# A change to a kernel

A Trainium2 kernel in raw Bass. Each change is traced through the code before it is run; then its result is given, and at the end why.

## The inputs

From the reference program:

~~~python
kernel_name = 'mk_cond_seq_d2_seqx_r8_5b48ae'
~~~

The reference program's inputs, by name, type and shape:

~~~text
x: float32 [32, 128, 128]
cond_1024: float32 [32, 128]
mask_BxSxSx11_ik0: int32 [32, 128, 128, 11]
L0_cond_W_mod: float32 [128, 768]
L0_cond_b_mod: float32 [768]
L0_cond_W_qkv: float32 [128, 3072]
L0_cond_W_out: float32 [1024, 128]
L0_cond_b_out: float32 [128]
L0_cond_W1: float32 [128, 512]
L0_cond_b1: float32 [512]
L0_cond_W2: float32 [512, 128]
L0_cond_b2: float32 [128]
L1_cond_W_self: float32 [128, 256]
L1_cond_b_self: float32 [128]
L1_cond_w_bias: float32 [11]
L1_cond_b_bias: float32 []
L1_cond_Wq: float32 [2, 128, 128]
L1_cond_bq: float32 [2, 128]
L1_cond_Wk: float32 [2, 128, 128]
L1_cond_bk: float32 [2, 128]
L1_cond_Wout: float32 [2, 16, 8, 128]
L1_cond_bout: float32 [2, 128]
~~~

## The kernel

This version passes the check below. Parts that the changes do not touch are left out, as marked.

~~~python
import numpy as np
import concourse.bass as bass
from concourse import mybir
from contextlib import ExitStack
B, T, D = 32, 128, 128
PAIRS = B // 2
HEADS, DH = 16, 64
INNER = HEADS * DH
CHUNKS = INNER // 128
MLP = 512
MCH = MLP // 128
EPS = 1e-5
QSCALE = DH ** -0.5
NG = 20
# ... lines 15 to 20 left out
BM = 2 * NG
# ... lines 22 to 33 left out
        self.parts = parts
class Step:
    def __init__(self, half, par):
        self.half, self.par, self.n = half, par, half * 2 + par
def zero_wait(eng, s, value):
    if not isinstance(value, int) or value > 0:
        eng.wait_ge(s, value)
KEPT = 12
def setup_phase(nc, g, a, ctx):
    def sb(name, shape, dt=F32):
        return ctx.enter_context(nc.sbuf_tensor(name, shape, dt))
    def sem(name):
        return ctx.enter_context(nc.semaphore(name))
# ... lines 47 to 82 left out
    def sync(sp):
# ... lines 84 to 102 left out
        for dst, src in kept:
            sp.dma_start(dst, src).then_inc(g.kept_loaded, 16)
    def gpsimd(pool):
        pool.memset(g.ident[:], 0.0).then_inc(ident_steps, 1)
        pool.wait_ge(ident_steps, 1)
        pool.affine_select(out=g.ident[:], in_=g.ident[:], compare_op=ALU.not_equal, fill=1.0, base=0,
                           pattern=[[-1, 128]], channel_multiplier=1).then_inc(ident_steps, 1)
        small = [(b2T[:], a["b2T"]),
                 (b_gate[:], a["b_mod"][ROW_OF * 128:ROW_OF * 128 + 128].partition_broadcast(B)),
                 (b_out[:], a["b_out"].partition_broadcast(B))]
        for dst, src in small:
            pool.dma_start(dst, src).then_inc(small_loaded, 16)
# ... lines 115 to 119 left out
    def scalar(act):
        act.wait_ge(cond_loaded, 16)
        act.activation(sigT[:], cT[:], ACT.Exp, scale=-1.0).then_inc(sig_exp, 1)
        for n in ORDER:
            act.wait_ge(wqkv_loaded[n], 16)
            cols = slice(n * SPLIT, (n + 1) * SPLIT)
            act.activation(g.wq_hi[:, cols], w_raw[:, cols], ACT.Copy,
                           scale=QSCALE if n < 2 else 1.0).then_inc(hi_ready, 1)
        act.wait_ge(w1_loaded, 16)
        act.activation(g.w1_hi[:], w1_raw[:], ACT.Copy).then_inc(hi_ready, 1)
# ... lines 130 to 154 left out
    def split(dve, k):
        n = ORDER[k]
        cols = slice(n * SPLIT, (n + 1) * SPLIT)
        dve.wait_ge(hi_ready, k + 1)
        dve.scalar_tensor_tensor(out=g.wq_lo[:, cols], in0=w_raw[:, cols],
                                 scalar=QSCALE if n < 2 else 1.0,
                                 in1=g.wq_hi[:, cols].bitcast(F32),
                                 op0=ALU.mult, op1=ALU.subtract).then_inc(g.part_split[k], 1)
# ... lines 163 to 173 left out
    def tensor(pe):
        pe.wait_ge(ident_steps, 2)
        multiply_identity(pe, WARM)
        pe.wait_ge(silu_steps, 3)
        pe.wait_ge(wmod_loaded, 16)
        for n, j in enumerate(COL_OF):
            last = pe.matmul(col_ps[:, n, :], w_mod[:, j, :], siluT[:], start=True, stop=True)
        last.then_inc(cols_ready, 1)
# ... lines 182 to 195 left out
def edge_phase(nc, g, ctx):
    def sem(name):
        return ctx.enter_context(nc.semaphore(name))
    TS = T // PAIRS
# ... lines 200 to 214 left out
    def sums_of(i, which):
        at = bass.ds(i * TS, TS) if not isinstance(i, int) else slice(i * TS, i * TS + TS)
        return g.sums[:, which].rearrange("p (j t) -> p j t", j=CELLS // TS)[:, :, at]
    def load(sp, i):
# ... lines 219 to 221 left out
        for c in range(ROWCH):
            dst = raw[:, BM + c * TS:BM + c * TS + TS, :].rearrange("p t l -> p (t l)")
            rows = g.adj[8 * c:8 * c + 8, 0:MAIN, toks, :] if c < 4 else g.adj[:, MAIN:NG, toks, :]
            sp.dma_start(dst, rows.rearrange("b m t l -> b m (t l)")).then_inc(cells_loaded, 16)
    def cast(act, i):
        act.wait_ge(cells_loaded, i * (16 * LOADS) + 16 * LOADS)
        zero_wait(act, labels_summed, i)
        act.activation(val, raw, ACT.Copy).then_inc(cells_cast, 1)
    def sum_cells(dve, i):
        dve.wait_ge(cells_cast, i + 1)
        dve.reduce_sum(sums_of(i, 0), val.rearrange("p (j k) l -> p j k l", k=TS), AX.X).then_inc(cells_summed, 1)
    def weigh(pool, i):
# ... lines 234 to 236 left out
    def sum_labels(dve, i):
# ... lines 238 to 241 left out
    def turn_sums(pe):
        pe.wait_ge(labels_summed, PAIRS)
# ... lines 244 to 248 left out
    def make_bias(dve):
        first = slice(0, PAIRS * BM)
        dve.tensor_scalar(off, g.sums[:, 0, first], 0.0, NEG, ALU.is_le, ALU.mult).then_inc(off_made, 1)
# ... lines 252 to 255 left out
        dve.tensor_copy(g.sums[:, 0, first].rearrange("p (i j k) -> p i j k", i=PAIRS, k=TS),
                        off.rearrange("p (j i k) -> p i j k", i=PAIRS, k=TS)).then_inc(g.edges_made, 1)
    def make_turned_bias(dve):
        first = slice(0, PAIRS * BM)
# ... lines 260 to 264 left out
        for src, at in from_rows(g.bank[0]):
# ... lines 266 to 268 left out
        for src, at in from_rows(g.bank[1]):
# ... lines 270 to 273 left out
    return Programs(load=load, wait_raw_free=wait_raw_free, cast=cast, sum_cells=sum_cells, weigh=weigh, sum_labels=sum_labels,
                    turn_sums=turn_sums, make_bias=make_bias,
                    make_turned_bias=make_turned_bias)
def attention_phase(nc, g, ctx, setup, ffn, graph, edges):
    def sb(name, shape, dt=F32):
        return ctx.enter_context(nc.sbuf_tensor(name, shape, dt))
    def sem(name):
        return ctx.enter_context(nc.semaphore(name))
# ... lines 282 to 289 left out
    xhat = sb("xhat", [128, 2, D])
# ... lines 291 to 293 left out
    qk = g.wide[:].rearrange("p (c w b t) -> p c w b t", c=CHUNKS, w=2, b=2)
# ... lines 295 to 299 left out
    pT = sb("pT", [128, 8, T])
    oT = sb("oT", [128, 2, CHUNKS, T])
    x1 = sb("x1", [128, 2, D])
# ... lines 303 to 308 stand in the diff
    ln_stats_made = sem("ln_stats_made")
    ln_var_eps = sem("ln_var_eps")
    ln_const_set = sem("ln_const_set")
# ... lines 312 to 321 left out
    exp_done = sem("exp_done")
    rsum_ready = sem("rsum_ready")
    p_ready = sem("p_ready")
    turn_full = [sem(f"turn_full{n}") for n in range(2)]
    turn_saved = [sem(f"turn_saved{n}") for n in range(2)]
    V1, XT, OUT, QK0, QK1, V0 = ((14, 1), 2, 3, (4, 5, 6, 7), (8, 9, 11, 12), (10, 13))
    TASKS = 14
    def in_body(i, k):
        if i < 0:
            return k not in (V1[1], OUT)
        if i == PAIRS:
            return k == OUT
        return k == V1[1] or (i > 0 if k == OUT else i < PAIRS - 1)
    def task_count(i, k):
        if not isinstance(i, int):
# ... lines 337 to 339 left out
    def wait_saved(eng, i, k):
        eng.wait_ge(proj_saved[k % 2], task_count(i, k))
    def wait_bank(eng, i, k):
# ... lines 343 to 355 stand in the diff
        for dst, src in ((x_gb, g.x_p[i]), (gate, g.rows_p[i][:, 0, :].partition_broadcast(128)),
                         (gate_b, g.rows_p[i][:, 1, :].partition_broadcast(128))):
            eng.dma_start(dst[:], src).then_inc(residual_loaded, 16)
    def sync(sp):
        def body(i):
            if more(i, 2):
                sp.wait_ge(xhat_ready, i * 2 + 4)
                load_x(sp, i + 2)
            if more(i, -1):
                wait_saved(sp, i, OUT)
                sp.dma_start(g.x1_p[i - 1], x1[:]).then_inc(x1_stored, 16)
                load_residual(sp, i)
            if more(i, 1):
                edges.parts["wait_raw_free"](sp, i + 1)
                edges.parts["load"](sp, i + 1)
        setup.parts["load_condition"](sp)
        load_x(sp, 0)
        setup.sync(sp)
        sp.wait_ge(xhat_ready, 2)
        load_x(sp, 1)
        setup.parts["wait_rows"](sp)
        load_residual(sp, 0)
# ... lines 378 to 384 stand in the diff
            pool.tensor_tensor(x_gb[:], x_gb[:], gate_b[:], ALU.add).then_inc(x_gb_ready, 1)
        def rstd_of(i):
            pool.wait_ge(ln_stats_made, i * 4 + 4)
            pool.tensor_tensor(rstd[:], meanvar[:, :, 1], ln_const[:, 0], ALU.add).then_inc(ln_var_eps, 1)
            pool.wait_ge(ln_var_eps, i + 1)
            pool.tensor_tensor(rstd[:], rstd[:], ln_const[:, 1], ALU.pow).then_inc(ln_rstd_made, 1)
        def normalise(i, unit):
            par = unit % 2
            pool.wait_ge(rsum_ready, i * 4 + (unit + 1))
            for grp in range(2):
                heads = slice(4 * grp, 4 * grp + 4)
                pool.tensor_tensor(p[:, par, heads, :], p[:, par, heads, :],
                                   p_rsum[:, par, heads].unsqueeze(2).broadcast_to([128, 4, T]),
                                   ALU.mult).then_inc(p_ready, 1)
        def body(i):
# ... lines 400 to 404 left out
            if more(i, -1):
                pool.wait_ge(x1_stored, i * 16)
            add_bias(i)
            normalise(i, 3)
            if more(i, 2):
                rstd_of(i + 2)
            if more(i, 1):
                normalise(i, 4)
# ... lines 413 to 415 left out
        pool.wait_ge(ln_const_set, 2)
        rstd_of(0)
        setup.parts["split_keys"](pool)
# ... lines 419 to 426 stand in the diff
            pe.wait_ge(xhat_ready, i * 2 + 4)
            wait_bank(pe, i, XT)
            for b in range(2):
                last = pe.transpose(proj_ps[0][:, b * T:b * T + T], xhat[:, b, :], g.ident[:])
            last.then_inc(proj_full[0], 1)
        def project_qk(i, k, parts=(None, None)):
            c = (QK0 + QK1).index(k)
            wait_bank(pe, i, k)
            for which in range(2):
                dst = proj_ps[k % 2][:, which * 256:which * 256 + 256]
                cols = slice(which * INNER + c * 128, which * INNER + c * 128 + 128)
                if parts[which] is not None:
                    setup.parts["wait_high"](pe, parts[which] + 1)
                pe.matmul(dst, g.wq_hi[:, cols], xT_hi[:], start=True, stop=False)
                pe.matmul(dst, g.wq_hi[:, cols], xT_lo[:], start=False, stop=False)
                if parts[which] is not None:
                    pe.wait_ge(g.part_split[parts[which]], 1)
                last = pe.matmul(dst, g.wq_lo[:, cols], xT_hi[:], start=False, stop=True)
            last.then_inc(proj_full[k % 2], 1)
        def project_v(i, k, half, b):
            wait_bank(pe, i, k)
            cols = slice(2 * INNER + half * 512, 2 * INNER + half * 512 + 512)
            toks = slice(b * T, b * T + T)
            dst = proj_ps[k % 2]
            pe.matmul(dst, xT_hi[:, toks], g.wq_hi[:, cols], start=True, stop=False)
            pe.matmul(dst, xT_hi[:, toks], g.wq_lo[:, cols], start=False, stop=False)
            pe.matmul(dst, xT_lo[:, toks], g.wq_hi[:, cols], start=False,
                      stop=True).then_inc(proj_full[k % 2], 1)
        def scores(i, unit, qk_body, qk_tasks):
            par, half, b = unit % 2, unit // 2 % 2, unit % 2
            for k in qk_tasks[2:]:
                wait_saved(pe, qk_body, k)
            zero_wait(pe, exp_done, i * 32 + (unit - 1) * 8)
            for j in range(4):
                for e in range(2):
                    rows = slice(64 * e, 64 * e + 64)
                    c = 4 * half + j
                    last = pe.matmul(s_ps[par][:, e, j, :], qk[rows, c, 0, b, :], qk[rows, c, 1, b, :],
                                     start=True, stop=True)
            last.then_inc(scores_ready, 1)
        def turn_p(i, unit, grp):
            par = unit % 2
            pe.wait_ge(p_ready, i * 8 + (2 * unit + grp + 1))
            pe.wait_ge(turn_saved[grp], i * 8 + (2 * unit + 1) if grp == 0 else i * 4 + (unit + 1))
            for m in range(4):
                last = pe.transpose(t_ps[grp][:, m * T:m * T + T], p[:, par, 4 * grp + m, :], g.ident[:])
            last.then_inc(turn_full[grp], 1)
        def probs_v(i, unit):
            half, b = unit // 2, unit % 2
            if half:
                wait_saved(pe, i - 1 + b, V1[b])
            else:
                wait_saved(pe, i - 1, V0[b])
            pe.wait_ge(turn_saved[0], i * 8 + (2 * unit + 2))
            pe.wait_ge(turn_saved[1], i * 4 + (unit + 2))
            for j in range(4):
                for e in range(2):
                    head = 8 * half + 2 * j + e
                    last = pe.matmul(t_ps[0][64 * e:64 * e + 64, j * T:j * T + T],
                                     v[:, b, head * DH:head * DH + DH], pT[:, 2 * j + e, :],
                                     start=True, stop=True)
            last.then_inc(turn_full[0], 1)
        def project_out(i):
            wait_bank(pe, i, OUT)
# ... lines 491 to 498 stand in the diff
            last.then_inc(proj_full[1], 1)
        def body(i):
            nxt = more(i, 1)
            scores(i, 2, i - 1, QK1)
            turn_p(i, 0, 0)
            project_v(i, V1[1], 1, 1)
            turn_p(i, 0, 1)
            if nxt:
                turn_x(i)
            if more(i, -1):
                project_out(i)
            probs_v(i, 0)
            scores(i, 3, i - 1, QK1)
# ... lines 512 to 525 left out
            if nxt:
                project_qk(i, QK1[1])
                project_v(i, V0[0], 0, 0)
            probs_v(i, 2)
            if nxt:
                scores(i, 5, i, QK0)
            turn_p(i, 3, 0)
            if nxt:
                project_qk(i, QK1[2])
            turn_p(i, 3, 1)
            if nxt:
                project_qk(i, QK1[3])
# ... lines 538 to 543 stand in the diff
        pe.wait_ge(xT_split, 2)
        project_qk(-1, QK0[0], parts=(0, 1))
        for k in QK0[1:]:
            project_qk(-1, k)
        setup.parts["make_rows"](pe)
        project_qk(-1, QK1[0], parts=(2, 3))
        setup.parts["wait_columns"](pe)
        scores(0, 0, -1, QK0)
        project_qk(-1, QK1[1])
        pe.wait_ge(g.part_split[4], 1)
        project_v(-1, V0[0], 0, 0)
        pe.wait_ge(g.row_steps, 2)
        scores(0, 1, -1, QK0)
        project_qk(-1, QK1[2])
        project_qk(-1, QK1[3])
# ... lines 559 to 565 stand in the diff
            act.wait_ge(proj_full[k % 2], task_count(i, k))
            act.activation(dst, proj_ps[k % 2], ACT.Copy).then_inc(proj_saved[k % 2], 1)
        def save_qk(i, k):
            c = (QK0 + QK1).index(k)
            save(i, k, qk[:, c].rearrange("p w b t -> p (w b t)"))
        def save_v(i, k, half, b):
            save(i, k, v[:, b, half * 512:half * 512 + 512])
        def save_turned(i, unit):
            act.wait_ge(turn_full[1], i * 4 + (unit + 1))
            act.activation(pT[:, 4:8, :].rearrange("p m t -> p (m t)"), t_ps[1], ACT.Copy).then_inc(turn_saved[1], 1)
        def exps(i, unit, first, count):
            par = unit % 2
            if first == 0:
                act.wait_ge(max_ready, i * 4 + (unit + 1))
            for m in range(first, first + count):
                j, e = m // 2, m % 2
                act.activation(p[:, par, m, :], s_ps[par][:, e, j, :], ACT.Exp,
                               bias=neg_max[:, par, 4 * e + j:4 * e + j + 1],
                               accum_out=p_sum[:, par, m:m + 1]).then_inc(exp_done, 1)
        def body(i):
            nxt = more(i, 1)
# ... lines 587 to 598 left out
            exps(i, 3, 2, 2)
            if nxt:
                save_qk(i, QK0[3])
            exps(i, 3, 4, 4)
            if nxt:
                save_qk(i, QK1[0])
            save_turned(i, 2)
            if nxt:
                save_qk(i, QK1[1])
                exps(i, 4, 0, 4)
                save_v(i, V0[0], 0, 0)
# ... lines 610 to 623 stand in the diff
        exps(0, 0, 0, 8)
# ... lines 625 to 631 stand in the diff
            for b in range(2):
                dve.bn_stats(stats[:, b, :], x_in[:, b, :]).then_inc(ln_stats_made, 1)
        def ln_aggregate():
            for b in range(2):
                dve.bn_aggr(meanvar[:, b, :], stats[:, b, :]).then_inc(ln_stats_made, 1)
        def ln_apply(i):
            dve.wait_ge(ln_rstd_made, i + 1)
            for b in range(2):
                dve.tensor_scalar(xhat[:, b, :], x_in[:, b, :], meanvar[:, b, 0:1], rstd[:, b:b + 1],
                                  ALU.subtract, ALU.mult).then_inc(xhat_ready, 1)
        def modulate(i):
# ... lines 643 to 647 left out
            xT = proj_ps[0][:, 0:2 * T]
# ... lines 649 to 653 left out
            dve.tensor_copy(xT_hi[:], xT).then_inc(xT_split, 1)
            dve.wait_ge(xT_split, i * 2 + 3)
            dve.tensor_tensor(xT_lo[:], xT, xT_hi[:].bitcast(F32), ALU.subtract).then_inc(xT_split, 1)
        def row_max(i, unit):
            par = unit % 2
            dve.wait_ge(scores_ready, i * 4 + (unit + 1))
            dve.tensor_reduce(out=neg_max[:, par, :].rearrange("p (e j) -> p e j", e=2), in_=s_ps[par],
                              op=ALU.max, axis=AX.X, negate=True).then_inc(max_ready, 1)
        def invert_sums(i, unit):
            par = unit % 2
            dve.wait_ge(exp_done, i * 32 + (8 * unit + 8))
            dve.reciprocal(p_rsum[:, par, :], p_sum[:, par, :]).then_inc(rsum_ready, 1)
        def save_turned(i, unit):
            dve.wait_ge(turn_full[0], i * 8 + (2 * unit + 1))
            dve.tensor_copy(pT[:, 0:4, :].rearrange("p m t -> p (m t)"), t_ps[0]).then_inc(turn_saved[0], 1)
        def save_oT(i, unit):
            half, b = unit // 2, unit % 2
            dve.wait_ge(turn_full[0], i * 8 + (2 * unit + 2))
            dve.tensor_copy(oT[:, b, 4 * half:4 * half + 4, :].rearrange("p c t -> p (c t)"),
                            t_ps[0]).then_inc(turn_saved[0], 1)
        def residual(i):
            flat = lambda t: t[:].rearrange("p b f -> p (b f)")
            dve.wait_ge(x_gb_ready, i)
            dve.wait_ge(proj_full[1], task_count(i, OUT))
            out = proj_ps[1][:, 0:2 * D]
            dve.tensor_tensor(out, out, flat(gate), ALU.mult).then_inc(gated, 1)
            dve.wait_ge(gated, i)
            dve.tensor_tensor(flat(x1), out, flat(x_gb), ALU.add).then_inc(proj_saved[1], 1)
        def body(i):
            nxt, second_next = more(i, 1), more(i, 2)
# ... lines 684 to 693 left out
            save_turned(i, 1)
            edges.parts["sum_cells"](dve, i)
# ... lines 696 to 698 left out
            invert_sums(i, 3)
            if nxt:
                row_max(i, 4)
            if second_next:
                dve.wait_ge(ln_stats_made, i * 4 + 10)
            save_turned(i, 2)
            if second_next:
# ... lines 706 to 713 stand in the diff
            save_turned(i, 3)
# ... lines 715 to 720 stand in the diff
        def save_first(k, dst):
            dve.wait_ge(proj_full[k % 2], task_count(-1, k))
            dve.tensor_copy(dst, proj_ps[k % 2]).then_inc(proj_saved[k % 2], 1)
        part = setup.parts
        part["make_silu"](dve)
# ... lines 726 to 729 left out
        part["save_columns"](dve, slice(0, 2))
        part["wait_first_columns"](dve)
        modulate(-1)
        part["split"](dve, 0)
        part["save_columns"](dve, slice(2, 5))
        for k in range(2, 4):
            part["split"](dve, k)
        part["save_rows"](dve)
        part["split"](dve, 4)
        ln_moments(1)
        row_max(0, 0)
        dve.wait_ge(ln_stats_made, 6)
        ln_aggregate()
        save_first(V0[0], v[:, 0, 0:512])
        part["split"](dve, 5)
        row_max(0, 1)
        save_first(QK1[2], qk[:, (QK0 + QK1).index(QK1[2])].rearrange("p w b t -> p (w b t)"))
        invert_sums(0, 0)
# ... lines 748 to 757 stand in the diff
    return Programs(sync=sync, gpsimd=gpsimd, tensor=tensor, scalar=scalar, vector=vector,
                    store_last_x1=store_last_x1)
def step_from(s, k):
    return Step(s.half + (s.par + k) // 2, (s.par + k) % 2)
def more(s, k):
    return not isinstance(s.n, int) or 0 <= s.n + k < PAIRS
def at(s, n):
    return isinstance(s.n, int) and s.n == n
def ffn_phase(nc, g, ctx, graph, edges):
    def sb(name, shape, dt=F32):
        return ctx.enter_context(nc.sbuf_tensor(name, shape, dt))
    def sem(name):
        return ctx.enter_context(nc.semaphore(name))
# ... lines 771 to 780 left out
    xhat = sb("f_xhat", [128, 2, D])
    mod_cols = sb("f_mod_cols", [128, 2, 2, COLS])
    gate_cols = sb("f_gate_cols", [128, 2, 2, COLS])
    xT = sb("f_xT", [128, 2, T])
    xT_hi = sb("f_xT_hi", [128, 2 * T], F32R)
    xT_lo = sb("f_xT_lo", [128, 2 * T], F32R)
    hT = g.wide[:, 0:2 * MCH * 2 * T].rearrange("p (n c t) -> p n c t", n=2, c=MCH)
# ... lines 788 to 794 stand in the diff
    x2_stored = g.x2_stored
    stats_made = sem("f_stats_made")
    meanvar_made = sem("f_meanvar_made")
# ... lines 798 to 807 left out
    gelu_done = sem("f_gelu_done")
    out_full = sem("f_out_full")
    gated = sem("f_gated")
# ... lines 811 to 818 stand in the diff
            body(Step(r, 1))
        for n in range(PAIRS - 6, PAIRS + 2):
# ... lines 821 to 826 stand in the diff
        def body(s):
            if more(s, 4):
                sp.wait_ge(xhat_ready, step_from(s, 2).n * 2 + 2)
                if at(step_from(s, 4), PAIRS - 1):
                    sp.wait_ge(g.x1_stored, PAIRS * 16)
                load_x(step_from(s, 4))
        sp.wait_ge(g.x1_stored, 2 * 16)
        load_x(Step(0, 0))
        load_x(Step(0, 1))
# ... lines 836 to 843 stand in the diff
            pool.wait_ge(meanvar_made, s.n * 2 + 2)
            pool.tensor_tensor(rstd[:], meanvar[:, :, 1], ln_const[:, 0], ALU.add).then_inc(var_eps, 1)
            pool.wait_ge(var_eps, s.n + 1)
            pool.tensor_tensor(rstd[:], rstd[:], ln_const[:, 1], ALU.pow).then_inc(rstd_made, 1)
# ... lines 848 to 850 left out
        def body(s):
            if more(s, 2) and not at(s, -1):
                rstd_of(step_from(s, 2))
            if more(s, -2):
                store(step_from(s, -2))
                if more(s, 0):
# ... lines 857 to 879 stand in the diff
                pe.wait_ge(xT_split, s.n * 2 + 2)
            for c in range(first, first + 2):
                dst, cols = hid_ps[s.par][:, c, :], slice(c * 128, c * 128 + 128)
                pe.matmul(dst, g.w1_hi[:, cols], xT_hi[:], start=True, stop=False)
                pe.matmul(dst, g.w1_hi[:, cols], xT_lo[:], start=False, stop=False)
                last = pe.matmul(dst, g.w1_lo[:, cols], xT_hi[:], start=False, stop=True)
# ... lines 886 to 899 left out
        def body(s):
            if more(s, 0):
                hidden(s, 0)
            if more(s, 1):
                turn(step_from(s, 1))
            if more(s, 0):
                hidden(s, 2)
            if at(s, PAIRS):
                output(step_from(s, -1))
                turn_back(step_from(s, -2))
                return
            if more(s, -2):
# ... lines 912 to 917 stand in the diff
            pe.wait_ge(gelu_done, PAIRS * 4)
            edges.parts["turn_sums"](pe)
            graph.parts["features_first"](pe)
        run_bodies(pe, body, start_graph)
# ... lines 922 to 928 stand in the diff
                act.activation(hT[:, s.par, c, :], hid_ps[s.par][:, c, :], ACT.Gelu,
                               bias=g.b1T[:, c:c + 1]).then_inc(gelu_done, 1)
        def modulate(s):
            act.wait_ge(mod_cols_ready, s.n + 1)
# ... lines 933 to 939 stand in the diff
            act.wait_ge(gate_cols_ready, s.n + 1)
            act.wait_ge(out_full, s.n + 1)
            zero_wait(act, turned_back, s.n)
            for b in range(2):
                last = act.activation(gatedT[:, b, :], out_ps[s.par][:, b * T:b * T + T], ACT.Identity,
                                      scale=gate_cols[:, s.par, b, 4:5], bias=gate_cols[:, s.par, b, 5:6])
            last.then_inc(gated, 1)
        def body(s):
            if more(s, 0):
                gelu(s, 0)
            if more(s, 1):
                modulate(step_from(s, 1))
            if more(s, 0):
                gelu(s, 2)
            if at(s, PAIRS - 1):
# ... lines 955 to 960 stand in the diff
            dve.wait_ge(x_loaded[s.par], s.half * 16 + 16)
            for b in range(2):
                dve.bn_stats(stats[:, b, :], x_in[:, s.par, b, :]).then_inc(stats_made, 1)
# ... lines 964 to 967 left out
        def normalise(s):
            dve.wait_ge(rstd_made, s.n + 1)
            for b in range(2):
                dve.tensor_scalar(xhat[:, b, :], x_in[:, s.par, b, :], meanvar[:, b, 0:1], rstd[:, b:b + 1],
                                  ALU.subtract, ALU.mult).then_inc(xhat_ready, 1)
        def copy_cols(dst, s, ready):
            at = bass.ds(s.n * 2, 2) if not isinstance(s.n, int) else slice(2 * s.n, 2 * s.n + 2)
            dve.tensor_copy(dst[:, s.par], g.modT[:, at, :]).then_inc(ready, 1)
        def split(s):
            flat = xT[:].rearrange("p b t -> p (b t)")
            dve.wait_ge(modulated, s.n + 1)
            zero_wait(dve, hid_full, s.n * 2)
            dve.tensor_copy(xT_hi[:], flat).then_inc(xT_split, 1)
            dve.wait_ge(xT_split, s.n * 2 + 1)
            dve.tensor_tensor(xT_lo[:], flat, xT_hi[:].bitcast(F32), ALU.subtract).then_inc(xT_split, 1)
        def residual(s):
            flat = lambda t: t[:, s.par].rearrange("p b f -> p (b f)")
            dve.wait_ge(res_loaded[s.par], s.half * 16 + 16)
            zero_wait(dve, x2_stored[s.par], s.half * 16)
            dve.wait_ge(turned_back, s.n + 1)
            dve.tensor_tensor(flat(x2), back_ps, flat(x_res), ALU.add).then_inc(x2_ready, 1)
        def sum_rows(s):
            at = bass.ds(s.n * 2, 2) if not isinstance(s.n, int) else slice(2 * s.n, 2 * s.n + 2)
            dve.wait_ge(x2_ready, s.n + 1)
            dve.reduce_sum(g.row_sums[:, at], x2[:, s.par], AX.X).then_inc(g.rows_summed, 1)
        def body(s):
# ... lines 994 to 999 left out
            if more(s, -2):
                residual(step_from(s, -2))
            if more(s, 1):
                split(step_from(s, 1))
            if more(s, -2):
                sum_rows(step_from(s, -2))
            if more(s, 2):
                normalise(step_from(s, 2))
        if part == "moments":
            moments(Step(0, 0))
            return
        if part == "normalise":
            normalise(Step(0, 0))
# ... lines 1013 to 1021 stand in the diff
    def sb(name, shape, dt=F32):
        return ctx.enter_context(nc.sbuf_tensor(name, shape, dt))
    def sem(name):
        return ctx.enter_context(nc.semaphore(name))
    def sems(name):
        return [sem(f"{name}{n}") for n in range(2)]
    HC = 128 // NG
# ... lines 1029 to 1039 left out
    xT = sb("g_xT", [128, 2 * T])
# ... lines 1041 to 1080 left out
    exp_done = sem("g_exp_done")
# ... lines 1082 to 1090 left out
    def run_bodies(eng, body):
        for n in range(-1, 4):
            body(Step(n // 2, n % 2))
        with eng.Fori(2, PAIRS // 2 - 2) as r:
            body(Step(r, 0))
            body(Step(r, 1))
        for n in range(PAIRS - 4, PAIRS + 1):
            body(Step(n // 2, n % 2))
# ... lines 1099 to 1102 left out
    def bias_at(s, b):
        at = s.n * BM + b * NG
        return slice(at, at + NG) if isinstance(s.n, int) else bass.ds(at, NG)
    def mask_values(pool):
# ... lines 1107 to 1109 left out
        for c in range(GCH):
            heads = min(HC, GH - c * HC)
            part = v_mask[:, c * HC:c * HC + heads, :]
# ... lines 1113 to 1118 left out
    def set_constants(dve):
# ... lines 1120 to 1129 left out
    def sync(sp):
# ... lines 1131 to 1139 left out
        def body(s):
            if more(s, 4):
                done = step_from(s, 2)
                sp.wait_ge(self_saved, done.n + 1)
                load(step_from(s, 4))
            if more(s, -1):
                store(step_from(s, -1))
                if more(s, 1):
                    load_res(step_from(s, 1))
# ... lines 1149 to 1153 left out
        for n in range(2):
            sp.wait_ge(g.x2_stored[n], PAIRS // 2 * 16)
        body(first_step)
        run_bodies(sp, body)
        for n in range(2):
            sp.wait_ge(y_stored[n], PAIRS // 2 * 16)
# ... lines 1160 to 1178 left out
        def body(s):
            if more(s, -1):
                sum_outputs(step_from(s, -1))
            if more(s, 1):
                add_output_bias(step_from(s, 1))
            if more(s, 2):
                block_keys(step_from(s, 2), 0)
                block_keys(step_from(s, 2), 1)
# ... lines 1187 to 1189 left out
    def tensor(pe, part=None):
        def turn_x(s):
            pe.wait_ge(x_loaded[s.par], s.half * 16 + 16)
# ... lines 1193 to 1236 left out
        def turn_w(s, b):
            pe.wait_ge(exp_done, unit_count(s, b))
# ... lines 1239 to 1260 left out
        def body(s):
            here, nxt, second = more(s, 0), more(s, 1), more(s, 2)
# ... lines 1263 to 1297 left out
    def scalar(act, first=False):
        def save_xT(s):
            act.wait_ge(xT_full, s.n + 1)
            act.activation(xT[:], turns_ps[:, 0:2 * T], ACT.Copy).then_inc(xT_saved, 1)
# ... lines 1302 to 1306 left out
        def copy_keys(s):
            act.wait_ge(selfT_saved, s.n + 1)
            zero_wait(act, v_full, unit_count(step_from(s, -2), 1))
            act.activation(kvT6[:, s.par], selfT[:, :, 0:NG].unsqueeze(2).broadcast_to([128, 2, HC, NG]),
                           ACT.Copy).then_inc(kv6_ready, 1)
# ... lines 1312 to 1324 left out
        def weights(s, b):
            act.wait_ge(shifted, unit_count(s, b))
            flat = w[:, b].rearrange("p d h m -> p (d h m)")
            act.activation(flat, flat, ACT.Exp).then_inc(exp_done, 1)
        def save_wT(s, b):
            for d in range(2):
# ... lines 1331 to 1335 left out
                act.activation(wT[0:rest, d, full_rows, :], wT_ps[d][0:rest, full_rows * T:GCH * T],
                               ACT.Copy).then_inc(wT_saved[d], 1)
        def body(s):
            here, nxt, second = more(s, 0), more(s, 1), more(s, 2)
# ... lines 1340 to 1361 left out
    def vector(dve, first=False):
        def find_nonzero(s):
            at = bass.ds(s.n * 2, 2) if not isinstance(s.n, int) else slice(2 * s.n, 2 * s.n + 2)
            dve.wait_ge(g.rows_summed, s.n + 1)
            dve.tensor_scalar(nonzero[:], g.row_sums[:, at], 0.0, None, ALU.not_equal).then_inc(nonzero_ready, 1)
        def save_self(s):
            dve.wait_ge(nonzero_ready, s.n + 1)
            dve.wait_ge(q_row_loaded[s.par], s.half * 16 + 16)
# ... lines 1370 to 1376 left out
        def save_v(s, b):
            dve.wait_ge(v_full, unit_count(s, b))
            dve.tensor_tensor(v_block[:, s.par, b, :, :, 0:GD], v_ps,
                              v_mask[:].unsqueeze(1).broadcast_to([KC, 2, GH, GD]), ALU.mult).then_inc(v_saved, 1)
        def add_bias(s, b):
            dve.wait_ge(aff_full, unit_count(s, b))
            dve.tensor_tensor(aff_ps[b], aff_ps[b],
                              g.sums[:, :, bias_at(s, b)].unsqueeze(2)
                              .broadcast_to([128, 2, GH, NG]),
                              ALU.add).then_inc(biased, 1)
        by_head = lambda t: t.rearrange("p (d h) -> p d h", d=2)
        def row_max(s, b):
            dve.wait_ge(biased, unit_count(s, b))
            dve.reduce_max(by_head(w_max[:, b]), aff_ps[b], AX.X).then_inc(max_ready, 1)
# ... lines 1391 to 1394 left out
        def invert_sums(s, b):
            dve.wait_ge(out_full, unit_count(s, b))
            dve.reciprocal(r_sum[:, b], out_ps[:, :, :, GD]).then_inc(r_sum_ready, 1)
# ... lines 1398 to 1402 left out
        def finish(s):
            dve.wait_ge(o_added, s.n * 2 + 2)
            dve.wait_ge(res_loaded[s.par], s.half * 16 + 16)
            zero_wait(dve, y_stored[s.par], s.half * 16)
# ... lines 1407 to 1409 left out
        def body(s):
            here, nxt, second = more(s, 0), more(s, 1), more(s, 2)
# ... lines 1412 to 1446 left out
    return Programs(sync=sync, gpsimd=gpsimd, tensor=tensor, scalar=scalar, vector=vector, mask_values=mask_values,
                    set_constants=set_constants,
                    turn_first=lambda pe: tensor(pe, "turn"), features_first=lambda pe: tensor(pe, "features"),
                    save_first=lambda act: scalar(act, True), self_first=lambda dve: vector(dve, True))
def build(nc, a):
    with ExitStack() as ctx:
        def sb(name, shape, dt=F32):
            return ctx.enter_context(nc.sbuf_tensor(name, shape, dt))
# ... lines 1455 to 1463 left out
        g.ident = sb("ident", [128, 128])
# ... lines 1465 to 1488 left out
        g.x1_stored = ctx.enter_context(nc.semaphore("x1_stored"))
# ... lines 1490 to 1493 left out
        g.wide = sb("wide", [128, CHUNKS * 2 * 2 * T])
        g.bank = [ctx.enter_context(nc.psum_tensor(f"banks{n}", [128, 1024], F32)) for n in range(4)]
        setup = setup_phase(nc, g, a, ctx)
        edges = edge_phase(nc, g, ctx)
        graph = graph_phase(nc, g, ctx, edges)
        ffn = ffn_phase(nc, g, ctx, graph, edges)
# ... lines 1500 to 1559 left out
~~~

## The check

Each version is built for the chip and then run in the instruction-level simulator with its race detector on. The run must end, and the outputs must be finite and agree with the reference within bounds. A version can fail by a data race, a semaphore race, a deadlock, NaN or inf, wrong values, a read of memory that it has not written, or a refusal by the build. The simulator fills memory that was never written with NaN and refuses most reads of bytes that still belong to an earlier tile.

## Change 1, to the kernel above

~~~diff
--- before.py
+++ after.py
@@ -303,6 +303,9 @@
     s_ps = [g.bank[n][:].rearrange("p (e j k) -> p e j k", e=2, j=4) for n in range(2)]
     t_ps = [g.bank[2][:, 512 * n:512 * n + 512] for n in range(2)]
     proj_ps = [g.bank[3][:, 512 * n:512 * n + 512] for n in range(2)]
+    last_pT = [pT, g.wide[:, CHUNKS * 2 * T:CHUNKS * 2 * T + 8 * T].rearrange("p (m t) -> p m t", m=8)]
+    last_ps = [t_ps[0], proj_ps[0]]
+    TURNED, WEIGHTED = (1, 2, 5, 6), (3, 4, 7, 8)
     x_loaded = sem("x_loaded")
     residual_loaded = sem("residual_loaded")
     x1_stored = g.x1_stored
@@ -343,13 +346,14 @@
         zero_wait(eng, proj_saved[k % 2], task_count(i, k) - 1)
     def more(i, k):
         return not isinstance(i, int) or 0 <= i + k < PAIRS
-    def run_bodies(eng, body):
+    LAST = PAIRS - 1
+    def run_bodies(eng, body, last_body):
         body(0)
         body(1)
         with eng.Fori(2, PAIRS - 2) as i:
             body(i)
         body(PAIRS - 2)
-        body(PAIRS - 1)
+        last_body()
     def load_x(eng, i):
         eng.dma_start(x_in[:], g.x_p[i]).then_inc(x_loaded, 16)
     def load_residual(eng, i):
@@ -378,7 +382,7 @@
         for k in range(6):
             sp.wait_ge(g.part_split[k], 1)
         edges.parts["load"](sp, 0)
-        run_bodies(sp, body)
+        run_bodies(sp, body, lambda: body(LAST))
     def gpsimd(pool):
         def add_bias(i):
             pool.wait_ge(residual_loaded, i * 48 + 48)
@@ -419,8 +423,16 @@
         rstd_of(1)
         setup.parts["store_rows"](pool)
         normalise(0, 0)
-        run_bodies(pool, body)
-        ffn.parts["rstd_first"](pool)
+        def last_body():
+            normalise(LAST, 1)
+            ffn.parts["rstd_first"](pool)
+            normalise(LAST, 2)
+            normalise(LAST, 3)
+            edges.parts["weigh"](pool, LAST)
+            ffn.parts["rstd_second"](pool)
+            pool.wait_ge(x1_stored, LAST * 16)
+            add_bias(LAST)
+        run_bodies(pool, body, last_body)
         graph.parts["mask_values"](pool)
     def tensor(pe):
         def turn_x(i):
@@ -491,8 +503,11 @@
             if isinstance(i, int) and i == 1:
                 pe.wait_ge(g.kept_loaded, KEPT * 16)
                 pe.wait_ge(g.w1_split, 1)
-            pe.wait_ge(turn_saved[0], i * 8 + 1)
-            for b in range(2):
+            if not (isinstance(i, int) and i == PAIRS):
+                pe.wait_ge(turn_saved[0], i * 8 + 1)
+            for b in range(2):
+                if isinstance(i, int) and i == PAIRS:
+                    pe.wait_ge(turn_saved[0], LAST * 8 + 1 + WEIGHTED[2 + b])
                 for c in range(CHUNKS):
                     last = pe.matmul(proj_ps[1][:, b * D:b * D + D], oT[:, b, c, :], g.w_out[:, c, :],
                                      start=(c == 0), stop=(c == CHUNKS - 1))
@@ -538,6 +553,54 @@
                 project_v(i, V0[1], 0, 1)
                 project_v(i, V1[0], 1, 0)
             probs_v(i, 3)
+        def turn_last(unit, grp):
+            pe.wait_ge(p_ready, LAST * 8 + (2 * unit + grp + 1))
+            if grp == 0 and unit == 0:
+                pe.wait_ge(turn_saved[0], LAST * 8 + 1)
+            elif grp == 0 and unit == 1:
+                wait_saved(pe, LAST - 1, V1[0])
+            elif grp == 0:
+                pe.wait_ge(turn_saved[0], LAST * 8 + 1 + WEIGHTED[unit - 2])
+            else:
+                pe.wait_ge(turn_saved[1], LAST * 4 + (unit + 1))
+            dst = t_ps[1] if grp else last_ps[unit % 2]
+            for m in range(4):
+                last = pe.transpose(dst[:, m * T:m * T + T], p[:, unit % 2, 4 * grp + m, :], g.ident[:])
+            last.then_inc(turn_full[grp], 1)
+        def last_probs_v(unit):
+            half, b = unit // 2, unit % 2
+            if half:
+                wait_saved(pe, LAST - 1 + b, V1[b])
+            else:
+                wait_saved(pe, LAST - 1, V0[b])
+            pe.wait_ge(turn_saved[0], LAST * 8 + 1 + TURNED[unit])
+            pe.wait_ge(turn_saved[1], LAST * 4 + (unit + 2))
+            for j in range(4):
+                for e in range(2):
+                    head = 8 * half + 2 * j + e
+                    last = pe.matmul(last_ps[unit % 2][64 * e:64 * e + 64, j * T:j * T + T],
+                                     v[:, b, head * DH:head * DH + DH], last_pT[unit % 2][:, 2 * j + e, :],
+                                     start=True, stop=True)
+            last.then_inc(turn_full[0], 1)
+        def last_body():
+            scores(LAST, 2, LAST - 1, QK1)
+            project_v(LAST, V1[1], 1, 1)
+            turn_last(0, 0)
+            turn_last(0, 1)
+            scores(LAST, 3, LAST - 1, QK1)
+            turn_last(1, 0)
+            turn_last(1, 1)
+            project_out(LAST)
+            pe.wait_ge(exp_done, LAST * 32 + 24)
+            ffn.parts["turn_first"](pe)
+            last_probs_v(0)
+            last_probs_v(1)
+            turn_last(2, 0)
+            turn_last(2, 1)
+            turn_last(3, 0)
+            turn_last(3, 1)
+            last_probs_v(2)
+            last_probs_v(3)
         setup.tensor(pe)
         turn_x(-1)
         setup.parts["stay_awake"](pe)
@@ -559,7 +622,7 @@
         project_v(-1, V0[1], 0, 1)
         pe.wait_ge(g.part_split[5], 1)
         project_v(-1, V1[0], 1, 0)
-        run_bodies(pe, body)
+        run_bodies(pe, body, last_body)
         project_out(PAIRS)
     def scalar(act):
         def save(i, k, dst):
@@ -610,14 +673,25 @@
                 exps(i, 4, 4, 4)
                 save_qk(i, QK1[2])
             save_turned(i, 3)
-            if not nxt:
-                ffn.parts["load_gelu"](act)
             if nxt:
                 save_qk(i, QK1[3])
                 exps(i, 5, 0, 4)
                 save_v(i, V0[1], 0, 1)
                 exps(i, 5, 4, 4)
                 save_v(i, V1[0], 1, 0)
+        def last_body():
+            save_v(LAST, V1[1], 1, 1)
+            act.wait_ge(turn_full[1], LAST * 4 + 1)
+            exps(LAST, 2, 0, 8)
+            act.wait_ge(turn_full[1], LAST * 4 + 2)
+            exps(LAST, 3, 0, 8)
+            edges.parts["cast"](act, LAST)
+            ffn.parts["load_gelu"](act)
+            save_turned(LAST, 2)
+            act.wait_ge(turn_full[1], LAST * 4 + 4)
+            act.activation(last_pT[1][:, 4:8, :].rearrange("p m t -> p (m t)"), t_ps[1],
+                           ACT.Copy).then_inc(turn_saved[1], 1)
+            ffn.parts["modulate_first"](act)
         setup.scalar(act)
         for k in QK0 + QK1[:2]:
             save_qk(-1, k)
@@ -625,7 +699,7 @@
         save_qk(-1, QK1[3])
         exps(0, 1, 0, 8)
         save_v(-1, V1[0], 1, 0)
-        run_bodies(act, body)
+        run_bodies(act, body, last_body)
     def vector(dve):
         def ln_moments(i):
             dve.wait_ge(x_loaded, i * 16 + 16)
@@ -706,8 +780,6 @@
                 ln_aggregate()
             edges.parts["sum_labels"](dve, i)
             save_oT(i, 2)
-            if not nxt:
-                ffn.parts["moments_first"](dve)
             if nxt:
                 row_max(i, 5)
                 invert_sums(i, 4)
@@ -715,6 +787,40 @@
             if second_next:
                 ln_apply(i + 2)
             save_oT(i, 3)
+        def save_last(unit, grp):
+            count = LAST * 4 + (unit + 1) if grp else LAST * 8 + TURNED[unit]
+            dve.wait_ge(turn_full[grp], count)
+            dve.tensor_copy(last_pT[unit % 2][:, 4 * grp:4 * grp + 4, :].rearrange("p m t -> p (m t)"),
+                            t_ps[1] if grp else last_ps[unit % 2]).then_inc(turn_saved[grp], 1)
+        def save_last_oT(unit):
+            half, b = unit // 2, unit % 2
+            dve.wait_ge(turn_full[0], LAST * 8 + WEIGHTED[unit])
+            dve.tensor_copy(oT[:, b, 4 * half:4 * half + 4, :].rearrange("p c t -> p (c t)"),
+                            last_ps[unit % 2]).then_inc(turn_saved[0], 1)
+        def last_body():
+            invert_sums(LAST, 1)
+            ffn.parts["moments_first"](dve)
+            row_max(LAST, 2)
+            save_last(0, 0)
+            save_last(0, 1)
+            row_max(LAST, 3)
+            save_last(1, 0)
+            save_last(1, 1)
+            invert_sums(LAST, 2)
+            ffn.parts["normalise_first"](dve)
+            invert_sums(LAST, 3)
+            residual(LAST)
+            save_last_oT(0)
+            save_last_oT(1)
+            save_last(2, 0)
+            save_last(3, 0)
+            edges.parts["sum_cells"](dve, LAST)
+            save_last_oT(2)
+            save_last_oT(3)
+            ffn.parts["split_first"](dve)
+            graph.parts["set_constants"](dve)
+            residual(PAIRS)
+            edges.parts["sum_labels"](dve, LAST)
         for n in range(2):
             dve.memset(neg_max[:], 0.0).then_inc(turn_saved[n], 1)
             dve.wait_ge(turn_saved[n], 1)
@@ -748,10 +854,7 @@
         ln_apply(1)
         save_first(V0[1], v[:, 1, 0:512])
         part["split_w1"](dve)
-        run_bodies(dve, body)
-        ffn.parts["normalise_first"](dve)
-        graph.parts["set_constants"](dve)
-        residual(PAIRS)
+        run_bodies(dve, body, last_body)
     def store_last_x1(sp):
         wait_saved(sp, PAIRS, OUT)
         sp.dma_start(g.x1_p[PAIRS - 1], x1[:]).then_inc(x1_stored, 16)
@@ -788,7 +891,7 @@
     gatedT = sb("f_gatedT", [128, 2, T])
     table_seen = sb("f_table_seen", [128, 1])
     hid_ps = [g.bank[n][:].rearrange("p (c t) -> p c t", c=MCH) for n in range(2)]
-    turn_ps = g.bank[2][:, 0:2 * T]
+    first_turn_ps, next_turn_ps = g.bank[0][:, 0:2 * T], g.bank[2][:, 0:2 * T]
     back_ps = g.bank[2][:, 512:512 + 2 * D]
     out_ps = [g.bank[3][:, 512 * n:512 * n + 2 * T] for n in range(2)]
     x_loaded, res_loaded = sems("f_x_loaded"), sems("f_res_loaded")
@@ -811,8 +914,8 @@
     turned_back = sem("f_turned_back")
     x2_ready = sem("f_x2_ready")
     tables_loaded = sem("f_tables_loaded")
-    def run_bodies(eng, body, start_graph):
-        for n in range(-1, 4):
+    def run_bodies(eng, body, start_graph, start=0):
+        for n in range(start, 4):
             body(Step(n // 2, n % 2))
         with eng.Fori(2, PAIRS // 2 - 3) as r:
             body(Step(r, 0))
@@ -821,6 +924,8 @@
             if n == PAIRS + 1 and start_graph:
                 start_graph(eng)
             body(Step(n // 2, n % 2))
+    def turn_ps(s):
+        return first_turn_ps if at(s, 0) else next_turn_ps
     def sync(sp, store_last_x1):
         def load_x(s):
             sp.dma_start(x_in[:, s.par], g.x1_p[s.n]).then_inc(x_loaded[s.par], 16)
@@ -836,8 +941,8 @@
         sp.wait_ge(g.x1_stored, (PAIRS - 1) * 16)
         body(Step(-1, 0))
         store_last_x1(sp)
-        run_bodies(sp, body, None)
-    def gpsimd(pool, first=False):
+        run_bodies(sp, body, None, start=-1)
+    def gpsimd(pool, part=None):
         def load_res(s):
             pool.dma_start(x_res[:, s.par], g.x1_p[s.n]).then_inc(res_loaded[s.par], 16)
         def rstd_of(s):
@@ -857,23 +962,25 @@
                     if at(s, PAIRS - 1):
                         pool.wait_ge(g.x1_stored, PAIRS * 16)
                     load_res(s)
-        if first:
+        if part == "second":
+            rstd_of(Step(0, 1))
+            return
+        if part == "first":
             pool.memset(ln_const[:, 0], EPS).then_inc(ln_const_set, 1)
             pool.memset(ln_const[:, 1], -0.5).then_inc(ln_const_set, 1)
             pool.wait_ge(ln_const_set, 2)
             rstd_of(Step(0, 0))
-            rstd_of(Step(0, 1))
             return
         pool.wait_ge(g.x1_stored, (PAIRS - 1) * 16)
         load_res(Step(0, 0))
         load_res(Step(0, 1))
         run_bodies(pool, body, None)
-    def tensor(pe):
+    def tensor(pe, first=False):
         def turn(s):
             pe.wait_ge(xhat_ready, s.n * 2 + 2)
             zero_wait(pe, modulated, s.n)
             for b in range(2):
-                last = pe.transpose(turn_ps[:, b * T:b * T + T], xhat[:, b, :], g.ident[:])
+                last = pe.transpose(turn_ps(s)[:, b * T:b * T + T], xhat[:, b, :], g.ident[:])
             last.then_inc(turned, 1)
         def hidden(s, first):
             if first == 0:
@@ -912,6 +1019,9 @@
                 turn_back(step_from(s, -2))
             if more(s, -1):
                 output(step_from(s, -1))
+        if first:
+            turn(Step(0, 0))
+            return
         def start_graph(pe):
             pe.wait_ge(gated, PAIRS - 1)
             graph.parts["turn_first"](pe)
@@ -922,7 +1032,7 @@
     def load_table(act, func, inc):
         act.wait_ge(g.kept_loaded, KEPT * 16)
         act.activation(table_seen[:], g.b1T[:, 0:1], func).then_inc(inc, 1)
-    def scalar(act):
+    def scalar(act, first=False):
         def gelu(s, first):
             act.wait_ge(hid_full, s.n * 2 + (first // 2 + 1))
             for c in range(first, first + 2):
@@ -933,7 +1043,7 @@
             act.wait_ge(turned, s.n + 1)
             zero_wait(act, xT_split, s.n * 2)
             for b in range(2):
-                last = act.activation(xT[:, b, :], turn_ps[:, b * T:b * T + T], ACT.Identity,
+                last = act.activation(xT[:, b, :], turn_ps(s)[:, b * T:b * T + T], ACT.Identity,
                                       scale=mod_cols[:, s.par, b, 3:4], bias=mod_cols[:, s.par, b, 2:3])
             last.then_inc(modulated, 1)
         def gate(s):
@@ -955,6 +1065,9 @@
                 load_table(act, ACT.Exp, tables_loaded)
             if more(s, -1):
                 gate(step_from(s, -1))
+        if first:
+            modulate(Step(0, 0))
+            return
         run_bodies(act, body, graph.parts["save_first"])
     def vector(dve, part=None):
         def moments(s):
@@ -1013,9 +1126,15 @@
             copy_cols(mod_cols, Step(0, 0), mod_cols_ready)
             moments(Step(0, 1))
             return
+        if part == "split":
+            split(Step(0, 0))
+            normalise(Step(0, 1))
+            return
         run_bodies(dve, body, graph.parts["self_first"])
     return Programs(sync=sync, gpsimd=gpsimd, tensor=tensor, scalar=scalar, vector=vector,
-                    rstd_first=lambda pool: gpsimd(pool, True), moments_first=lambda dve: vector(dve, "moments"),
+                    rstd_first=lambda pool: gpsimd(pool, "first"), rstd_second=lambda pool: gpsimd(pool, "second"),
+                    turn_first=lambda pe: tensor(pe, True), modulate_first=lambda act: scalar(act, True),
+                    split_first=lambda dve: vector(dve, "split"), moments_first=lambda dve: vector(dve, "moments"),
                     normalise_first=lambda dve: vector(dve, "normalise"),
                     load_gelu=lambda act: load_table(act, ACT.Gelu, tables_loaded))
 def graph_phase(nc, g, ctx, edges):
~~~

### Trace

1. The hunks in order.
- Attention buffers: `last_pT` adds a view of `g.wide`, columns 2048 to 3072. `last_ps` is `t_ps[0]` and `proj_ps[0]`. `TURNED` and `WEIGHTED` give positions among eight `turn_full[0]`/`turn_saved[0]` counts.
- `run_bodies`: body 15 becomes `last_body()`. SP keeps `body(LAST)`.
- Pool: a `last_body` with normalise 1, 2, 3, ffn rstd first and second, weigh, add_bias.
- PE: `project_out(PAIRS)` waits per b. New `turn_last`, `last_probs_v` and `last_body`, with ffn `turn_first` inside.
- ACT: a `last_body`. DVE now saves group 1 for units 0 and 1, and ACT saves it for 2 and 3.
- DVE: a `last_body` with `moments_first` second, before `residual(LAST)`.
- ffn: pair 0 turns in `bank[0]`. Body -1 is split into parts, and only SP starts at -1.

2. PSUM and task numbers. `V1 = (14, 1)`, so `V1[0]` is task 14 (bank parity 0) and `V1[1]` is task 1 (parity 1). For i = 15, `in_body` leaves only `V1[1]` and `OUT`, both in `proj_ps[1]`. Is `proj_ps[0]` free for unit 1? `turn_last(1, 0)` does `wait_saved(pe, LAST - 1, V1[0])`, the last task of parity 0. That line closes it.

3. Counts on `turn_full[0]`, base 120. PE order is turn 0 (1), turn 1 (2), probs 0 (3), probs 1 (4), turn 2 (5), turn 3 (6), probs 2 (7), probs 3 (8). `TURNED = (1, 2, 5, 6)` and `WEIGHTED = (3, 4, 7, 8)` match. DVE saves in the same order, from 121 because of the opening memset. `turn_last(2, 0)` waits for 124, the oT save of unit 0 out of `t_ps[0]`; `turn_last(3, 0)` waits for 125, unit 1 out of `proj_ps[0]`. Both agree.

4. Does `turn_saved[1]` mix DVE and ACT increments? Base 61. DVE raises it to 62 and 63. ACT's save for unit 2 waits for `turn_full[1] >= 63`, and PE reaches that only in `turn_last(2, 1)`, after waiting for `turn_saved[1] >= 63`. The two writers are ordered.

5. Does `last_pT[1]` overwrite live q and k? `qk` uses 512 columns per c, so 2048 to 3072 is c = 4 and 5, read by `scores` of units 2 and 3. Both are issued before `turn_last(1, 0)`. The Trainium skill's page "TensorE: Matmul & The Clock Gate" states that matmuls start and complete in program order, so `turn_full` for unit 1 covers those reads. `hT` takes columns 0 to 2048, so there is no overlap.

6. Is p reused safely? `exps(LAST, 2, 0, 8)` writes `p[:, 0]` after `act.wait_ge(turn_full[1], LAST * 4 + 1)`, raised by `turn_last(0, 1)`, later than `turn_last(0, 0)` on PE. Unit 3 waits for `LAST * 4 + 2` likewise. `p_rsum` for units 2 and 3 is rewritten after `exp_done`, which follows those waits and so follows Pool's normalise of the earlier unit. This closes.

7. `turn_first` writes `bank[0]`, which is `s_ps[0]`. PE first waits for `exp_done >= 504`, all eight exps of unit 2, and unit 3 uses `s_ps[1]`. No score remains live in that bank.

8. Where does `moments_first` get its input? DVE's sequence is:
`invert_sums(LAST, 1)`
`ffn.parts["moments_first"](dve)`
`row_max(LAST, 2)` ... `residual(LAST)`.
`moments(Step(0, 0))` begins with `dve.wait_ge(x_loaded[s.par], s.half * 16 + 16)`, so the ffn's `x_loaded[0]` must reach 16. The only increment printed is `load_x` in ffn's `sync`: `sp.wait_ge(g.x1_stored, 2 * 16)`, then `load_x(Step(0, 0))`.

9. Can SP issue that load before DVE goes on? The attention `sync` ends with `run_bodies(sp, body, lambda: body(LAST))`. With i = 15, `more(15, 2)` is false and `more(15, -1)` is true (14 lies in 0 to 15), so SP runs `wait_saved(sp, i, OUT)` and then `sp.dma_start(g.x1_p[i - 1], x1[:])`. `more(15, 1)` is false. The wait is on `proj_saved[1]` at `task_count(15, 3)`.

10. Who raises `proj_saved[1]` to that count? On parity 1 in body 15 the tasks are 1 and 3. ACT's `save_v(LAST, V1[1], 1, 1)` gives the first. Task 3 is given only by `residual(LAST)`, whose last line does `.then_inc(proj_saved[1], 1)`. On DVE it stands after `moments_first`.

11. Could a later increment fill the count instead? The next one of parity 1 is `residual(PAIRS)`, also later on DVE. ACT has no other parity-1 save in `last_body`. No.

12. Is ffn's `sync` surely behind attention's on SP? The build lines that call both are left out. ffn's `sync` first waits for `x1_stored >= 32`, raised by stores inside attention's SP bodies 1 and 2, so it cannot precede them on SP. It ends by calling `store_last_x1(sp)`, which stores pair 15 after all of attention. Bodies 2 to 13 are a `Fori` and the last body follows in the same function; no printed line places an ffn load inside it. The structure fixes the order as attention first, then ffn.

13. The cycle: DVE waits for `x_loaded[0] >= 16` in `moments_first`. SP, which must issue that load, waits for `proj_saved[1]` from `residual(LAST)`. `residual(LAST)` waits behind `moments_first` on DVE. In the version before, `moments_first` stood after `save_oT(i, 2)`. The exact place of `residual` in that body is in left-out lines, but a passing run needs it before `moments_first`.

14. What the other engines do then. `row_max(LAST, 2)` never runs, so ACT stops at `max_ready` in `exps(LAST, 2, 0, 8)`. Pool does `normalise(LAST, 1)` and stops in `rstd_first` at `meanvar_made >= 2`. PE can transpose unit 0, then stops at `scores(LAST, 3)` or at `turn_last(1, 0)` at the latest. In `turn_last(1, 1)` it would wait for `turn_saved[1] >= 62`, which DVE never gives. None of them can issue the load.

15. Remaining places, briefly. `split_first` on DVE waits for `modulated`, given by ACT's `modulate_first` as its last act. That needs `turned` from `turn_first` and mod columns from `normalise_first`, both earlier, so no second cycle shows. `rstd_second` on Pool overwrites `rstd` after `meanvar_made >= 4`. `moments(Step(0, 1))` follows `normalise(Step(0, 0))` on DVE, so `rstd` has been read or is ordered by the moments' increments.

16. Weighing. The buffer reuse and all counts traced hold. The move of `moments_first` ahead of `residual(LAST)` closes a DVE and SP cycle that no timing avoids, and it is met before any output of the last pair. The forecast is a hang; the only reserve is the unseen build code that joins the SP programs.

Verdict before the run: it deadlocks (chance of passing: 4 in 100).

### Result

The version deadlocked.

~~~text
DeadlockException: Deadlock detected!
simulate(): machine quiescent with 47 timeline(s) still parked — deadlock:
  core 0 I-2040: parked on SemWait { wait: SyncWait { sync_type: semaphore, id: 227, ant_name: Some("turn_saved1"), wait_mode: sem_ge_imm, wait_value: Some(62), wait_reg: None }, receive_overhead_ns: 29 }
  core 0 I-211: parked on SemWait { wait: SyncWait { sync_type: semaphore, id: 218, ant_name: Some("proj_saved1"), wait_mode: sem_ge_imm, wait_value: Some(111), wait_reg: None }, receive_overhead_ns: 0 }
  core 0 I-3664: parked on SemWait { wait: SyncWait { sync_type: semaphore, id: 220, ant_name: Some("max_ready"), wait_mode: sem_ge_imm, wait_value: Some(63), wait_reg: None }, receive_overhead_ns: 8 }
[cut]
~~~

## Trying a fix

Steps 9 to 13 found it. `proj_saved1` at 111 is the count at `task_count(15, OUT)`, likely SP's wait; `max_ready` at 63 is ACT's in `exps(LAST, 2, 0, 8)`; `turn_saved1` at 62 is PE's in `turn_last(1, 1)`. The list of 47 is cut. `moments_first` and `normalise_first` must follow `residual(LAST)`.

~~~diff
--- before.py
+++ after.py
@@ -800,5 +800,4 @@
         def last_body():
             invert_sums(LAST, 1)
-            ffn.parts["moments_first"](dve)
             row_max(LAST, 2)
             save_last(0, 0)
@@ -808,7 +807,8 @@
             save_last(1, 1)
             invert_sums(LAST, 2)
-            ffn.parts["normalise_first"](dve)
             invert_sums(LAST, 3)
             residual(LAST)
+            ffn.parts["moments_first"](dve)
+            ffn.parts["normalise_first"](dve)
             save_last_oT(0)
             save_last_oT(1)
~~~

`residual(LAST)` needs `project_out(LAST)`, which PE issues before `turn_first`, and Pool's `normalise(LAST, 1)`, which stands before `rstd_first`. So SP can store pair 14 and load the ffn's pair 0 before DVE waits for it, and `normalise_first` still precedes every DVE wait on PE work behind `turn_first`. No count changes. The risk is a race or wait in left-out lines that the deadlock hid, as the rest of the last body has never run. Chance of passing: 80 in 100.

The patched version passed the check.

The run confirms that the new DVE order ends, without race or wrong value; it was not run on a chip. The patch cures the cycle by putting the ffn moments and normalise later than change 1 did: behind `residual(LAST)`, but still ahead of the last body's oT saves. Pool's `normalise(LAST, 2)` now waits, through `rstd_first`, for `residual(LAST)`. The first try's "must follow `residual(LAST)`" is too strong: the loads wait only for `2 * 16` and, as far as the printed lines show, could be issued before SP's `body(LAST)`.

## Why change 1 failed

The rule comes from the code: each engine passes its waits in program order, so a wait may not stand ahead of work that its own signal needs, even by way of another engine. The Trainium skill's page "Debugging Trainium Hangs" names unsatisfiable semaphore waits as a cause of hangs, so a chip would hang too (not run).

Before the change, `moments_first` came after `save_oT(i, 2)`, likely behind `residual` in the left-out part of that body.

The trace in hindsight. The forecast was right. Steps 8 to 13 decided it: the load's only issuer, SP's wait, its only producer, and that producer's place behind `moments_first`. Step 14 is false where it says PE "stops at `scores(LAST, 3)` or at `turn_last(1, 0)` at the latest". `scores(LAST, 3)` needs `exp_done` 496, given by unit 1's exps, and `turn_last(1, 0)` needs `p_ready` 123, which `normalise(LAST, 1)` gives. PE gets into `turn_last(1, 1)` and parks there. Step 12 is false where it says that ffn's `sync` "ends by calling `store_last_x1(sp)`": `run_bodies(sp, body, None, start=-1)` follows that call, which does not touch the cycle. Its order of the two SP programs rested on left-out build lines; the message and the pass of the patched version, which moves only DVE calls, support it. That pass is also consistent with the reuse and counts closed in steps 2 to 7.

To carry over. When a phase's first step is hoisted into an earlier phase on one engine, find the engine that issues its input load. Check that no wait ahead of that load needs work now queued behind the hoisted step.
